# A change to a kernel

A Trainium2 kernel in raw Bass. Each change is traced through the code before it is run; then its result is given, and at the end why.

## The inputs

The reference program's inputs, by name, type and shape:

~~~text
x: float32 [16, 32, 128]
ctx_768: float32 [16, 512, 96]
L0_xattn_W_d2v: float32 [128, 96]
L0_xattn_b_d2v: float32 [128]
L0_xattn_W_img: float32 [128, 128]
L0_xattn_b_img: float32 [128]
L0_xattn_W_txt: float32 [128, 128]
L0_xattn_b_txt: float32 [128]
L0_xattn_W_att0: float32 [64, 128]
L0_xattn_b_att0: float32 [64]
L0_xattn_W_att1: float32 [64, 128]
L0_xattn_b_att1: float32 [64]
L0_xattn_W_f1: float32 [512, 256]
L0_xattn_b_f1: float32 [512]
L0_xattn_W_f2: float32 [128, 512]
L0_xattn_b_f2: float32 [128]
L0_attn_W_q: float32 [128, 128]
L0_attn_W_k: float32 [32, 128]
L0_attn_W_v: float32 [32, 128]
L0_attn_W_o: float32 [128, 128]
L0_ffn_gate_w1: float32 [128, 128]
L0_ffn_gate_b1: float32 [128]
L0_ffn_gate_w2: float32 [8, 128]
L0_ffn_gate_b2: float32 [8]
L0_ffn_W1: float32 [512, 128]
L0_ffn_b1: float32 [512]
L0_ffn_W2: float32 [128, 512]
L0_ffn_b2: float32 [128]
L0_ffn_TW1: float32 [8, 512, 128]
L0_ffn_Tb1: float32 [8, 512]
L0_ffn_TW2: float32 [8, 128, 512]
L0_ffn_Tb2: float32 [8, 128]
L1_xattn_Wq: float32 [128, 128]
L1_xattn_bq: float32 [128]
L1_xattn_Wk: float32 [96, 128]
L1_xattn_bk: float32 [128]
L1_xattn_Wv: float32 [96, 128]
L1_xattn_bv: float32 [128]
L1_xattn_Wo: float32 [128, 128]
L1_xattn_bo: float32 [128]
L1_attn_Wq: float32 [128, 128]
L1_attn_bq: float32 [128]
L1_attn_Wk: float32 [128, 128]
L1_attn_bk: float32 [128]
L1_attn_Wv: float32 [128, 128]
L1_attn_bv: float32 [128]
L1_attn_Wm: float32 [128, 128]
L1_attn_bm: float32 [128]
L1_ffn_w_freq_real: float32 [128, 128]
L1_ffn_w_freq_imag: float32 [128, 128]
L1_ffn_bias: float32 [128]
~~~

## The kernel

This version passes the check below. Parts that the changes do not touch are left out, as marked.

~~~python
import numpy as np
import concourse.bass as bass
from concourse import mybir
from contextlib import ExitStack
B, S, D = 16, 32, 128
P, DC = 512, 96
N = B * S
T = N // 128
CP = B * P
NCH = CP // 512
FF = 512
FC = FF // 128
E = 8
E1 = E + 1
H, HD = 16, 8
R = 4
LN_EPS = 1e-5
HEAD_SCALE = float(HD) ** -0.5
OFFSET = 1152.0
MAGIC = 1.5 * 2.0 ** 23 + 0x6400 + 128
ROUND = 1.5 * 2.0 ** 23
F16_TOP = 2048.0
MAX_FACTOR = 1024.0
MAX_FACTOR_PAIR = float(np.full(2, MAX_FACTOR, np.float16).view(np.float32)[0])
CLIP = 10000.0
X_COLS = {"d2v": (0, 128), "img": (128, 128), "txt": (256, 128), "att0": (384, 64),
          "att1": (448, 64), "f1": (512, 1024), "f2": (1536, 512)}
X_COUNT = [DC * D, D * D, D * D, D * 64, D * 64, 2 * D * FF, FF * D]
A_NAMES = ["q0", "k0", "v0", "o0", "gate1", "wo", "q1", "k1", "v1", "m1", "wr", "wi", "wk", "wv"]
A_COL = {n: 128 * i for i, n in enumerate(A_NAMES)}
A_WQR = 128 * len(A_NAMES)
A_G2 = A_WQR + 512
A_END = A_G2 + E
C_ID, C_COS, C_SIN = 0, 128, 192
C_HM, C_RM, C_MK0, C_MK1 = 256, 260, 264, 392
C_DC, C_DS, C_DCN, C_DSN, C_CNT = 520, 648, 776, 904, 1032
C_END = 1040
K_D2V, K_IMG, K_ATT, K_F1, K_G1, K_Z = 0, 1, 2, 3, 7, 8
K_BK, K_BV, K_BQR = 9, 10, 11
K_Q1, K_K1, K_V1 = 15, 16, 17
K_B1, K_TB1 = 18, 22
K_END = K_TB1 + FC * E
R_TXT, R_A0, R_A1, R_F2, R_BO, R_BM, R_FB, R_B2, R_G2 = (128 * i for i in range(9))
R_BQ = R_G2 + E
R_END = R_BQ + 128
Y_BANK = ((6, 7, 0), (1, 2, 3))
def perceiver(nc, x_in, ctx_in, wx_in, wa_in, w1_in, w2_in, const_in, cols_in, rows_in, factors_in, out):
    f32, bf16, f16 = mybir.dt.float32, mybir.dt.bfloat16, mybir.dt.float16
    ALU, ACT, AX = mybir.AluOpType, mybir.ActivationFunctionType, mybir.AxisListType.X
    ctx = ExitStack()
    with ctx:
        def sb(name, shape, dt=f32):
            return ctx.enter_context(nc.sbuf_tensor(name, shape, dt))
        def sem(name):
            return ctx.enter_context(nc.semaphore(name))
        cx = sb("cx", [128, CP])
        yq = sb("yq", [128, CP])
        big = sb("big", [128, 2, CP])
        w1 = sb("w1", [128, E1 * FF])
        wa = sb("wa", [128, A_END])
        sa = sb("sa", [128, 2048 + B * R * 36])
        tern = sb("tern", [128, 2048], bf16)
        cst = sb("cst", [128, C_END])
        cols = sb("cols", [128, K_END])
        rows = sb("rows", [128, R_END])
        ones = sb("ones", [128, 128])
        identh = sb("identh", [128, 128], f16)
        mparts = sb("mparts", [128, 2, R, 3], f16)
        mrest = sb("mrest", [128, 2, R])
        identb = sb("identb", [128, 128], bf16)
        maskb = sb("maskb", [128, 2, 128], bf16)
        noff = sb("noff", [128, 128], bf16)
        x = sb("x", [128, T, D])
        xn = sb("xn", [128, T, D])
        tmp = sb("tmp", [128, T, D])
        fused = sb("fused", [128, T, D])
        xT = sb("xT", [128, N])
        qTs = sb("qTs", [128, N])
        bn = sb("bn", [128, T, 6])
        mv = sb("mv", [128, T, 2])
        veps = sb("veps", [128, T])
        rstd = sb("rstd", [128, T])
        mhalf = sb("mhalf", [128, T])
        sm = sb("sm", [128, 464])
        diag = sb("diag", [128, 128])
        avg = sb("avg", [128, B])
        avgq = sb("avgq", [128, B])
        avgb = sb("avgb", [128, B], bf16)
        qb = sb("qb", [128, T, D], bf16)
        qT = sb("qT", [128, N], bf16)
        csum = sb("csum", [128, B])
        meanv = sb("meanv", [128, B])
        flags = sb("flags", [128, 2], mybir.dt.int32)
        gbc = sb("gbc", [128, E, B])
        gtok = sb("gtok", [128, T, E])
        mb1 = sb("mb1", [128, FC, B])
        mix = sb("mix", [128, 512])
        lin = sb("lin", [128, 128])
        PS = ctx.enter_context(nc.psum_tensor("PS", [128, 8, 512], f32))
        kv_off = xT[:, 0:128]
        wx = sa[:, 0:2048]
        ft = mix[:, 256:512].rearrange("p (a b) -> p a b", a=2)
        kexp = sa[:, 0:2048].rearrange("p (h n) -> p h n", h=4)
        vexp = sa[:, 2048:].rearrange("p (b r c) -> p b r c", b=B, r=R)
        zz = sa[:, 0:E * N].rearrange("p (e n) -> p e n", e=E)
        work = w1[:, FF:FF + 2048].rearrange("p (r n) -> p r n", r=4)
        wt = w1[:, FF + 2048:FF + 4096].rearrange("p (r n) -> p r n", r=4)
        xrep = w1[:, FF + 2048:FF + 4096]
        nd = w1[:, FF + 2048:FF + 3072].rearrange("p (v n) -> p v n", v=2)
        w2 = yq[:, 0:FC * E1 * D].rearrange("p (c e d) -> p c e d", c=FC, e=E1)
        u = yq[:, FC * E1 * D:FC * E1 * D + FC * N].rearrange("p (c n) -> p c n", c=FC)
        qe = yq[:, 0:4096].bitcast(f16).rearrange("p (r b n) -> p r b n", r=R, b=B)
        pt8 = yq[:, 4096:8192].rearrange("p (s n) -> p s n", s=8)
        pt4 = w1[:, FF:FF + 2048].rearrange("p (s n) -> p s n", s=4)
        tb2 = tern[:, :].bitcast(f32)
        qs16 = tern[:, :].bitcast(f16).rearrange("p (r n) -> p r n", r=R)
        y16 = yq[:, :].bitcast(f16).rearrange("p (n two) -> p n two", two=2)[:, :, 0]
        khl = yq[:, :].bitcast(f16).rearrange("p (two n) -> p two n", two=2)
        kst = big[:, :, :].rearrange("p a n -> p (a n)").bitcast(f16).rearrange("p (r n) -> p r n", r=R)
        ident = cst[:, C_ID:C_ID + 128]
        hm = cst[:, C_HM:C_HM + 4]
        rm = cst[:, C_RM:C_RM + 4]
        M_V, M_G, M_SI, M_INV = 0, 20, 30, 40
        M_ABS, M_WS, M_TH, M_NTH = 50, 58, 66, 74
        M_SC = 82
        M_NMX, M_DEN, M_RD = 96, 104, 112
        M_Z4, M_RD64 = 124, 128
        M_AL, M_BE, M_ES, M_BKS, M_BQS, M_QB = 192, 193, 194, 195, 196, 200
        M_ABC = 204
        M_MX = 208
        M_HM = 224
        M_MAG, M_WA = 250, 251
        M_SAM = 256
        M_BND = 320
        M_LO, M_HI = M_BND + 6, M_BND + 7
        M_NAN = 336
        S_BANK, ST_BANK, M_BANK, O_BANK = (0, 1, 2), (3, 4), 7, (5, 6)
        def s1(i, n=1):
            return sm[:, i:i + n]
        KEYS_AFTER_ROUND = (((2, 2), (3, 3)), ((6, 2), (7, 3), (8, 4), (9, 5)))
        KEYS_IN_FF = ((10, 4), (11, 6), (12, 0), (13, 1), (14, 2), (15, 3))
        VALUES = (tuple((c, c % 4) for c in range(8)),
                  tuple((c, 4 + (c - 8) % 3) for c in range(8, 11)),
                  tuple((c, 5 + c % 2) for c in range(11, NCH)))
        LAG_T, LAG_O, ROWS_AT = 8, 13, 2
        VALUE_STEPS = [(b, r) for b in range(3) for r in range(1, R)][:len(VALUES[2])]
        P_BANK = (4, 6)
        MIX_BANK = (6, 7, 4, 5)
        def pt(i):
            return pt8[:, i % 12, :] if i % 12 < 8 else pt4[:, i % 12 - 8, :]
        def head_queries(r, h):
            return qe[0:96, r, :, 32 * h:32 * h + 32]
        def split_queries(r):
            return qs16[0:96, r, :].rearrange("p (b q) -> p b q", q=S)
        def col(i, n=1):
            return cols[:, i:i + n]
        def row(i, n=128):
            return rows[:, i:i + n]
        def A(name, p=128):
            return wa[0:p, A_COL[name]:A_COL[name] + 128]
        def TW(name):
            c, n = X_COLS[name]
            return tern[:, c:c + n]
        names = ["ld_x", "ld_wx", "ld_wa", "ld_w1", "ld_w2", "ld_cst", "ld_cols", "ld_rows", "ld_tb2", "kst_done",
                 "out_done", "consts", "casts", "wabs", "ws_ps", "ln_veps", "ln_rstd", "ln_out", "gm_diag", "gm_ps",
                 "ternary", "txt_q", "txt_tp", "txt_qT", "txt_ps", "fk_tok", "fk_tp", "fkT",
                 "scale_ready", "f2_scale", "vp_ev", "ft_ok", "ctx_sums", "clip_step", "flag_ok", "nan_ok", "quant_dve", "quant_act", "quant_pool", "ctx_mm", "ctx_ev",
                 "kv_off_ps", "kv_mm", "kv_ev", "sc_ps", "sc_max", "sc_exp", "sc_tp", "sc_tev", "sc_teva", "pv_ps", "pv_read",
                 "f1_in", "f1_tp", "f1_qT", "f1_ps", "f1_ev", "f2_qd", "f2_qa", "f2_ps", "x_up", "x_tile", "x_done", "k_plain", "k_evp",
                 "xt_ps", "xt_ev", "xrep_ok", "qk_ps", "q_ev", "k_evd", "k_eva", "v_ps", "v_ev", "vones", "sa_ps", "sa_sub", "sa_exp",
                 "sa_tp", "sa_tevd", "sa_teva", "sa_pv", "sa_o", "ot_ps", "ot_ev", "wo_ps",
                 "g_ps", "g_relu", "g_x", "g_bc_ps", "z_ready", "u_ps", "u_pre", "u_act", "y_ps", "y_used",
                 "kp_ps", "kp_h", "kp_l", "vp_ps", "bound_in", "bound_ps", "scales_ok", "root_in", "root",
                 "lq_ps", "lq_ev", "lq_low", "lq_e", "lq_e2", "lq_e3", "key_ones", "ls_ps", "ls_max", "ls_parts", "split", "sum_step", "ls_rows_ps", "ls_rows", "lt_raw", "lt_clipped",
                 "lt_ps", "lt_exp", "lo_ps", "den_sum", "nan_marks", "nan_max",
                 "ft_ps", "lin_ps", "lin_ok", "fin_ps", "dve_link", "act_link", "pool_link"]
        s = {n: sem(n) for n in names}
        ld_ws = [sem(f"ld_ws{e}") for e in range(1, E1)]
        ld_ctx = [sem(f"ld_ctx{i}") for i in range(8)]
        block = ctx.enter_context(nc.Block())
        def chunk(c):
            return slice(512 * c, 512 * c + 512)
        def tile(t):
            return slice(128 * t, 128 * t + 128)
        @block.sync
        def _(sp):
            sp.dma_start(x[:, :, :], x_in.rearrange("(t p) d -> p t d", p=128)).then_inc(s["ld_x"], 16)
            sp.dma_start(cst[:, :], const_in).then_inc(s["ld_cst"], 16)
            sp.dma_start(wx, wx_in).then_inc(s["ld_wx"], 16)
            sp.dma_start(cols[:, :], cols_in).then_inc(s["ld_cols"], 16)
            w = CP // 8
            for i in range(8):
                sp.dma_start(cx[0:DC + 1, i * w:(i + 1) * w], ctx_in[:, i * w:(i + 1) * w]).then_inc(ld_ctx[i], 16)
            sp.dma_start(rows[:, :], rows_in[:, 0:R_END]).then_inc(s["ld_rows"], 16)
            sp.dma_start(wa[:, :], wa_in).then_inc(s["ld_wa"], 16)
            sp.dma_start(w1[:, 0:FF], w1_in[:, 0:FF]).then_inc(s["ld_w1"], 16)
            sp.wait_ge(s["f2_ps"], 1)
            sp.dma_start(tb2, rows_in[:, R_END:R_END + E * D]).then_inc(s["ld_tb2"], 16)
            sp.wait_ge(s["pv_ps"], 2 * T)
            sp.dma_start(big[96:99, :, :].rearrange("p a n -> p (a n)"), factors_in).then_inc(s["key_ones"], 16)
            sp.wait_ge(s["kp_h"], NCH)
            sp.wait_ge(s["kp_l"], NCH)
            for r in range(R):
                for part in range(3):
                    sp.dma_start(kst[32 * part:32 * part + 32, r, :],
                                 khl[32 * r:32 * r + 32, part % 2, :]).then_inc(s["kst_done"], 16)
            sp.wait_ge(s["kst_done"], 3 * R * 16)
            sp.dma_start(w2, w2_in.rearrange("p (c e d) -> p c e d", c=FC, e=E1)).then_inc(s["ld_w2"], 16)
            sp.wait_ge(s["sa_pv"], 1)
            for e in range(1, E1):
                sp.dma_start(w1[:, e * FF:(e + 1) * FF], w1_in[:, e * FF:(e + 1) * FF]).then_inc(ld_ws[e - 1], 16)
            for t in range(T):
                sp.wait_ge(s["x_done"], t + 1)
                sp.dma_start(out[128 * t:128 * t + 128, :], x[:, t, :]).then_inc(s["out_done"], 16)
            sp.wait_ge(s["out_done"], 16 * T)
        @block.gpsimd
        def _(pool):
            links = [0]
            def link(ins):
                links[0] += 1
                ins.then_inc(s["pool_link"], 1)
                pool.wait_ge(s["pool_link"], links[0])
            def rstd_of(n):
                pool.wait_ge(s["ln_veps"], n + 1)
                pool.tensor_tensor(rstd[:, :], veps[:, :], mhalf[:, :], ALU.pow).then_inc(s["ln_rstd"], 1)
            pool.memset(mhalf[:, :], -0.5)
            link(pool.memset(sm[:, :], 0.0))
            pool.memset(s1(M_MAG), MAGIC)
            pool.memset(s1(M_QB + 2), 0.5)
            pool.memset(noff[:, :], -OFFSET)
            pool.memset(ones[:, :], 1.0).then_inc(s["consts"], 1)
            rstd_of(0)
            pool.wait_ge(s["ld_cst"], 16)
            pool.tensor_copy(identb[:, :], ident)
            pool.tensor_copy(identh[:, :], ident)
            pool.tensor_copy(maskb[:, :, :], cst[:, C_MK0:C_MK0 + 256].rearrange("p (a b) -> p a b", a=2))\
                .then_inc(s["casts"], 1)
            def quantise(layer, src, pn):
                pool.wait_ge(s["scale_ready"], layer + 1)
                for c in range(1, NCH, 4):
                    pool.tensor_scalar(yq[0:pn, chunk(c)], src[0:pn, chunk(c)], sm[0:pn, M_INV + layer:M_INV + layer + 1],
                                       MAGIC, ALU.mult, ALU.add).then_inc(s["quant_pool"], 1)
            def last_keys_head(k):
                pool.wait_ge(s["k_plain"], k + 1)
                pool.tensor_scalar(kexp[:, 3, :], mix[:, :], hm[:, 3:4], 1.0, ALU.mult, ALU.mult).then_inc(s["k_evp"], 1)
            def value_ones(k):
                for b in range(B):
                    last = pool.tensor_copy(vexp[:, b, :, 32:36], rm.unsqueeze(1).broadcast_to([128, R, 4]))
                last.then_inc(s["vones"], 1)
            quantise(0, cx, DC)
            quantise(1, big[:, 0, :], 128)
            quantise(2, big[:, 0, :], 128)
            pool.wait_ge(s["root_in"], 1)
            pool.tensor_tensor(s1(M_QB + 1), s1(M_QB), s1(M_QB + 2), ALU.pow).then_inc(s["root"], 1)
            value_ones(0)
            rstd_of(1)
            last_keys_head(0)
            rstd_of(2)
            pool.wait_ge(s["u_ps"], FC)
            value_ones(1)
            rstd_of(3)
            for r in range(R):
                pool.wait_ge(s["lq_low"], r + 1)
                pool.tensor_scalar(head_queries(r, 3), split_queries(r), hm[0:96, 3:4], 1.0, ALU.mult, ALU.mult)\
                    .then_inc(s["lq_e3"], 1)
            rstd_of(4)
            last_keys_head(1)
            rstd_of(5)
        @block.scalar
        def _(act):
            links = [0]
            def link(ins):
                links[0] += 1
                ins.then_inc(s["act_link"], 1)
                act.wait_ge(s["act_link"], links[0])
            def affine(o, i, scale=1.0, bias=0.0, func=ACT.Identity, **kw):
                return nc.scalar.activation(o, i, func, bias=bias, scale=scale, **kw)
            act.wait_ge(s["ld_wx"], 16)
            act.wait_ge(s["consts"], 1)
            for n, (c, w) in enumerate(X_COLS.values()):
                last = nc.scalar.activation(big[:, 0, c:c + w], wx[:, c:c + w], ACT.Abs, accum_out=s1(M_ABS + n))
            last.then_inc(s["wabs"], 1)
            def quantise(layer, src, pn):
                act.wait_ge(s["scale_ready"], layer + 1)
                for c in range(3, NCH, 4):
                    affine(yq[0:pn, chunk(c)], src[0:pn, chunk(c)], scale=sm[0:pn, M_INV + layer:M_INV + layer + 1],
                           bias=sm[0:pn, M_MAG:M_MAG + 1]).then_inc(s["quant_act"], 1)
            def ctx_evacuate(layer, bias, with_sum=False):
                for c in range(NCH):
                    act.wait_ge(s["ctx_mm"], NCH * layer + c + 1)
                    kw = {"accum_out": avg[:, c:c + 1]} if with_sum else {}
                    affine(big[:, 0, chunk(c)], PS[:, c % 4, :], scale=s1(M_SC + layer), bias=bias, **kw)\
                        .then_inc(s["ctx_ev"], 1)
            for b in range(B):
                act.wait_ge(ld_ctx[b // 2], 16)
                last = affine(big[0:DC + 1, 1, chunk(b)], cx[0:DC + 1, chunk(b)], accum_out=csum[0:DC + 1, b:b + 1])
            last.then_inc(s["ctx_sums"], 1)
            quantise(0, cx, DC)
            act.wait_ge(s["ld_cols"], 16)
            ctx_evacuate(0, col(K_D2V))
            act.wait_ge(s["ld_wa"], 16)
            nc.scalar.activation(mix[:, 0:128], A("wk"), ACT.Abs)
            nc.scalar.activation(mix[:, 128:256].rearrange("p (r n) -> p r n", r=R),
                                 wa[:, A_WQR:A_WQR + 512].rearrange("p (r n) -> p r n", r=R)[:, :, 0:32],
                                 ACT.Square).then_inc(s["bound_in"], 1)
            act.wait_ge(s["ft_ps"], 1)
            nc.scalar.copy(ft[:, 0, :], PS[:, 4, 0:128])
            affine(ft[:, 1, :], PS[:, 4, 128:256], scale=-1.0).then_inc(s["ft_ok"], 1)
            act.wait_ge(s["txt_tp"], 1)
            nc.scalar.copy(qT[:, :], PS[:, 6, 0:256].bitcast(bf16)).then_inc(s["txt_qT"], 1)
            quantise(1, big[:, 0, :], 128)
            ctx_evacuate(1, col(K_IMG), True)
            act.wait_ge(s["lin_ps"], 1)
            nc.scalar.copy(lin[:, :], PS[:, 6, 384:512]).then_inc(s["lin_ok"], 1)
            quantise(2, big[:, 0, :], 128)
            ctx_evacuate(2, col(K_ATT))
            def key_high(c, bank):
                act.wait_ge(s["kp_ps"], c + 1)
                affine(khl[:, 0, chunk(c)], PS[:, bank, :], scale=s1(M_AL)).then_inc(s["kp_h"], 1)
            act.wait_ge(s["scales_ok"], 1)
            for j in range(2):
                act.wait_ge(s["fk_tp"], j + 1)
                affine(xT[:, :], PS[:, 7, :], scale=float(D) ** -0.5).then_inc(s["fkT"], 1)
                for t in range(T):
                    act.wait_ge(s["sc_max"], T * j + t + 1)
                    if j:
                        act.wait_ge(s["sc_tp"], t + 1)
                    nc.scalar.activation(work[:, t, :], PS[:, t, :], ACT.Exp, bias=s1(M_NMX + t),
                                         accum_out=s1(M_DEN + t)).then_inc(s["sc_exp"], 1)
                for t in range(1, T, 2):
                    act.wait_ge(s["sc_tp"], T * j + t + 1)
                    nc.scalar.copy(wt[:, t, :], PS[:, 4 + t % 2, :]).then_inc(s["sc_teva"], 1)
                    key_high(4 * j + t // 2, t // 2)
                for c, bank in KEYS_AFTER_ROUND[j]:
                    key_high(c, bank)
            act.wait_ge(s["f1_tp"], 1)
            nc.scalar.copy(qT[:, :], PS[:, 6, 0:256].bitcast(bf16)).then_inc(s["f1_qT"], 1)
            for fc in range(FC):
                act.wait_ge(s["f1_ps"], fc + 1)
                affine(work[:, fc, :], PS[:, fc, :], scale=s1(M_SC + 5), bias=col(K_F1 + fc), func=ACT.Relu)\
                    .then_inc(s["f1_ev"], 1)
            for c, bank in KEYS_IN_FF[:2]:
# ... lines 343 to 348 left out
            def context_values(part, step=None):
                for c, bank in VALUES[part] if step is None else VALUES[part][step:step + 1]:
                    act.wait_ge(s["vp_ps"], c + 1)
                    nc.scalar.copy(cx[:, chunk(c)], PS[:, bank, :]).then_inc(s["vp_ev"], 1)
            context_values(0)
            def rows_to_features(n):
                act.wait_ge(s["xt_ps"], n)
                nc.scalar.copy(xT[:, :], PS[:, 7, :]).then_inc(s["xt_ev"], 1)
# ... lines 357 to 361 left out
                def values(half):
                    act.wait_ge(s["v_ps"], 2 * k + half + 1)
                    b0 = 8 * (1 - half)
                    src = PS[:, 4 + b0 // 4:6 + b0 // 4, :].rearrange("p a (b r c) -> p (a b) r c", b=4, r=R)
                    for h in range(4):
                        affine(vexp[:, b0:b0 + 8, :, 8 * h:8 * h + 8], src[:, :, :, 8 * h:8 * h + 8],
                               scale=rm[:, h:h + 1]).then_inc(s["v_ev"], 1)
# ... lines 369 to 416 left out
        def _(dve):
            V = nc.vector
            links = [0]
            def link(ins):
                links[0] += 1
                ins.then_inc(s["dve_link"], 1)
                dve.wait_ge(s["dve_link"], links[0])
# ... lines 424 to 443 left out
                V.tensor_scalar(veps[:, :], mv[:, :, 1], LN_EPS, None, ALU.add).then_inc(s["ln_veps"], 1)
# ... lines 445 to 453 left out
            def maximum_of(i):
                n_gmax[0] += 1
                dve.wait_ge(s["gm_ps"], n_gmax[0])
                link(V.tensor_reduce(s1(M_G + i), PS[:, 7, 0:128], AX, ALU.max))
            def scales_of(i, ws):
                link(V.tensor_scalar(s1(M_SI + i), s1(M_G + i), 1e-8, 1.0 / 127.0, ALU.max, ALU.mult))
                V.tensor_tensor(s1(M_SC + i), s1(ws), s1(M_SI + i), ALU.mult)
                return V.reciprocal(s1(M_INV + i), s1(M_SI + i))
            def global_scale(i, ncols, ws, meanwhile=None):
                if ncols > 1:
                    link(V.tensor_reduce(s1(M_V + 18), s1(M_V, ncols), AX, ALU.max))
                v = s1(M_V + 18) if ncols > 1 else s1(M_V)
                V.tensor_scalar(diag[:, :], ident, v, None, ALU.mult).then_inc(s["gm_diag"], 1)
                if meanwhile is not None:
                    meanwhile()
                maximum_of(i)
                return scales_of(i, ws)
            dve.wait_ge(s["ld_x"], 16)
            dve.wait_ge(s["consts"], 1)
            layer_norm(0, xn)
            link(V.tensor_reduce(s1(M_V), xn[:, :, :].rearrange("p t d -> p (t d)"), AX, ALU.max,
                                 apply_absolute_value=True))
            dve.wait_ge(s["ld_cst"], 16)
            V.tensor_scalar(diag[:, :], ident, s1(M_V), None, ALU.mult).then_inc(s["gm_diag"], 1)
            def ctx_maxima(i0, i1):
                for i in range(i0, i1):
                    w = CP // 8
                    dve.wait_ge(ld_ctx[i], 16)
                    last = V.tensor_reduce(sm[0:DC, M_V + i:M_V + i + 1], cx[0:DC, i * w:(i + 1) * w], AX, ALU.max,
                                           apply_absolute_value=True)
                return last
            def ternary_of(which):
                for n, (c, w) in enumerate(X_COLS.values()):
                    if n in which:
                        last = V.tensor_scalar(tern[:, c:c + w], wx[:, c:c + w], s1(M_NTH + n), None, ALU.is_lt)
                link(last)
                for n, (c, w) in enumerate(X_COLS.values()):
                    if n in which:
                        V.scalar_tensor_tensor(tern[:, c:c + w], wx[:, c:c + w], s1(M_TH + n), tern[:, c:c + w],
                                               ALU.is_gt, ALU.subtract).then_inc(s["ternary"], 1)
# ... lines 494 to 498 left out
            def weight_scales():
                dve.wait_ge(s["ws_ps"], 1)
                link(V.tensor_tensor(s1(M_WS, 7), PS[:, 6, 0:7], cst[:, C_CNT:C_CNT + 7], ALU.mult))
                link(V.tensor_scalar(s1(M_WS, 7), s1(M_WS, 7), 1e-5, None, ALU.max))
                V.tensor_scalar(s1(M_TH, 7), s1(M_WS, 7), 0.5, None, ALU.mult)
                V.tensor_copy(sm[0:64, M_WA:M_WA + 1], sm[0:64, M_WS + 3:M_WS + 4])
                V.tensor_copy(sm[64:128, M_WA:M_WA + 1], sm[64:128, M_WS + 4:M_WS + 5])
                link(V.tensor_scalar(s1(M_NTH, 7), s1(M_WS, 7), -0.5, None, ALU.mult))
                ternary_of((0,))
            for layer in range(3):
                src, pn = (cx, DC) if layer == 0 else (big[:, 0, :], 128)
                if layer:
                    for c in range(NCH):
                        dve.wait_ge(s["ctx_ev"], NCH * (layer - 1) + c + 1)
                        last = V.tensor_reduce(s1(M_V + c), big[:, 0, chunk(c)], AX, ALU.max, apply_absolute_value=True)
                    link(last)
                last = global_scale(layer, 8 if layer == 0 else NCH, (M_WS, M_WS + 1, M_WA)[layer],
                                    weight_scales if layer == 0 else None)
                last.then_inc(s["scale_ready"], 1)
                dve.wait_ge(s["scale_ready"], layer + 1)
                for c in range(0, NCH, 2):
                    V.tensor_scalar(yq[0:pn, chunk(c)], src[0:pn, chunk(c)], sm[0:pn, M_INV + layer:M_INV + layer + 1],
                                    MAGIC, ALU.mult, ALU.add).then_inc(s["quant_dve"], 1)
# ... lines 522 to 526 left out
                elif layer == 1:
# ... lines 528 to 530 left out
                    dve.wait_ge(s["txt_ps"], 1)
                    dve.wait_ge(s["ld_rows"], 16)
                    V.scalar_tensor_tensor(fused[:, :, :], PS[:, 5, :].rearrange("p (t d) -> p t d", t=T), s1(M_SC + 3),
                                           row(R_TXT).unsqueeze(1).broadcast_to([128, T, D]), ALU.mult, ALU.add)
            def bound_step(n):
                if n == 0:
# ... lines 537 to 561 left out
            dve.wait_ge(s["lin_ok"], 1)
            dve.wait_ge(s["ld_cols"], 16)
            for c in range(NCH):
                dve.wait_ge(s["kv_mm"], c + 1)
                V.tensor_tensor(big[:, 1, chunk(c)].rearrange("p (k n) -> p k n", k=4),
                                PS[:, 4 + c % 2, :].rearrange("p (k n) -> p k n", k=4),
                                kv_off.unsqueeze(1).broadcast_to([128, 4, 128]), ALU.add).then_inc(s["kv_ev"], 1)
                if c % 2:
                    bound_step(c // 2)
            def key_low(c, bank):
                dve.wait_ge(s["kp_h"], c + 1)
                V.scalar_tensor_tensor(khl[:, 1, chunk(c)], PS[:, bank, :], s1(M_AL), khl[:, 0, chunk(c)],
                                       ALU.mult, ALU.subtract).then_inc(s["kp_l"], 1)
            for j in range(2):
# ... lines 576 to 587 left out
                dve.wait_ge(s["fk_tok"], j + 1)
                V.scalar_tensor_tensor(fused[:, :, :], row(R_A0 + 128 * j).unsqueeze(1).broadcast_to([128, T, D]), 0.1,
                                       fused[:, :, :], ALU.mult, ALU.add)
                for t in range(0, T, 2):
# ... lines 592 to 612 left out
            for c, bank in ((5, 1),) + KEYS_AFTER_ROUND[1]:
                key_low(c, bank)
            V.tensor_tensor(x[:, :, :], x[:, :, :], row(R_F2).unsqueeze(1).broadcast_to([128, T, D]), ALU.add)
            for fc in range(FC):
                dve.wait_ge(s["f1_ev"], fc + 1)
# ... lines 618 to 632 left out
            pair = xn[:, :, :].rearrange("p t (n two) -> p t n two", two=2)
            cos = cst[:, C_COS:C_COS + 64].unsqueeze(1).broadcast_to([128, T, 64])
            sin = cst[:, C_SIN:C_SIN + 64].unsqueeze(1).broadcast_to([128, T, 64])
            V.tensor_tensor(fused[:, :, 0:64], pair[:, :, :, 0], cos, ALU.mult)
            V.tensor_tensor(tmp[:, :, 0:64], pair[:, :, :, 1], sin, ALU.mult)
# ... lines 638 to 641 left out
            def self_attention(k):
                dve.wait_ge(s["xt_ev"], (1, 4)[k])
                V.tensor_copy(xrep.rearrange("p (b h q) -> p b h q", b=B, h=4),
                              xT[:, :].rearrange("p (b q) -> p b q", q=S).unsqueeze(2).broadcast_to([128, B, 4, S]))\
                    .then_inc(s["xrep_ok"], 1)
                dve.wait_ge(s["qk_ps"], 2 * k + 2)
# ... lines 648 to 652 left out
                for r in range(R):
# ... lines 654 to 657 left out
                    V.tensor_tensor(work[:, r, :].rearrange("p (g n) -> p g n", n=S), sc,
                                    mx.unsqueeze(2).broadcast_to([128, 16, S]), ALU.subtract).then_inc(s["sa_sub"], 1)
                for r in (0, 2):
                    dve.wait_ge(s["sa_tp"], R * k + r + 1)
# ... lines 662 to 667 left out
                for a in range(2):
                    rd = s1(M_RD64 + 32 * a, 32).rearrange("p (g h) -> p g h", h=4).unsqueeze(3)\
                        .broadcast_to([128, 8, 4, HD])
                    last = V.tensor_tensor(tmp[:, 2 * a:2 * a + 2, :].rearrange("p t (r h d) -> p (t r) h d", r=R, h=4),
                                           pv[a][:, :, 0:32].rearrange("p g (h d) -> p g h d", h=4), rd, ALU.mult)
                last.then_inc(s["sa_o"], 1)
            def add_bias(r):
                link(V.tensor_tensor(x[:, :, :], x[:, :, :], row(r).unsqueeze(1).broadcast_to([128, T, D]), ALU.add))
            self_attention(0)
            layer_norm(2, xn, s["ln_out"], (s["wo_ps"], 0))
            dve.wait_ge(s["g_relu"], 1)
            link(V.tensor_reduce(s1(M_HM, 16), fused[:, :, :].rearrange("p t (b q) -> p (t b) q", q=S), AX, ALU.add))
            V.tensor_tensor(mix[:, 0:128].rearrange("p (e b) -> p e b", e=E),
                            wa[:, A_G2:A_G2 + E].unsqueeze(2).broadcast_to([128, E, B]),
                            s1(M_HM, 16).unsqueeze(1).broadcast_to([128, E, B]), ALU.mult).then_inc(s["g_x"], 1)
            dve.wait_ge(s["g_bc_ps"], 1)
            link(V.scalar_tensor_tensor(gbc[:, :, :], PS[:, 1, 0:128].rearrange("p (e b) -> p e b", e=E), 1.0 / S,
                                        row(R_G2, E).unsqueeze(2).broadcast_to([128, E, B]), ALU.mult, ALU.add))
            for e in range(E):
                V.tensor_tensor(zz[:, e, :].rearrange("p (b q) -> p b q", q=S), xT[:, :].rearrange("p (b q) -> p b q", q=S),
                                gbc[:, e, :].unsqueeze(2).broadcast_to([128, B, S]), ALU.mult).then_inc(s["z_ready"], 1)
            be = "p (c b e) -> p c b e"
            link(V.tensor_tensor(mix[:, :].rearrange(be, c=FC, b=B),
                                 gbc[:, :, :].rearrange("p e b -> p b e").unsqueeze(1).broadcast_to([128, FC, B, E]),
                                 col(K_TB1, FC * E).rearrange("p (c e) -> p c e", c=FC).unsqueeze(2)
                                 .broadcast_to([128, FC, B, E]), ALU.mult))
            link(V.tensor_reduce(mb1[:, :, :], mix[:, :].rearrange(be, c=FC, b=B), AX, ALU.add))
            link(V.tensor_tensor(mb1[:, :, :], mb1[:, :, :], col(K_B1, FC).unsqueeze(2).broadcast_to([128, FC, B]), ALU.add))
            te = "p (t e b) -> p t e b"
            link(V.tensor_tensor(mix[:, 0:128].rearrange(te, t=T, e=E),
                                 gbc[:, :, :].rearrange("p e (t b) -> p t e b", t=T),
                                 rm.unsqueeze(1).unsqueeze(1).broadcast_to([128, T, E, 4]), ALU.mult))
            link(V.tensor_reduce(gtok[:, :, :], mix[:, 0:128].rearrange(te, t=T, e=E), AX, ALU.add))
            add_bias(R_B2)
            dve.wait_ge(s["ld_tb2"], 16)
            for e in range(E):
                for t in range(T):
# ... lines 705 to 707 left out
                if e % 2:
                    fc = e // 2
                    dve.wait_ge(s["u_ps"], fc + 1)
                    V.tensor_tensor(u[:, fc, :].rearrange("p (b q) -> p b q", q=S),
                                    PS[:, 2 + fc, :].rearrange("p (b q) -> p b q", q=S),
                                    mb1[:, fc, :].unsqueeze(2).broadcast_to([128, B, S]), ALU.add).then_inc(s["u_pre"], 1)
            for t in range(T):
                for g in range(3):
# ... lines 716 to 740 left out
            def clip(i):
                sc = PS[:, S_BANK[i % 3], :]
                V.tensor_copy(mix[:, :], sc).then_inc(s["clip_step"], 1)
                dve.wait_ge(s["clip_step"], 3 * i + 1)
                V.tensor_tensor(mix[:, :], mix[:, :], mix[:, :], ALU.not_equal).then_inc(s["clip_step"], 1)
                dve.wait_ge(s["clip_step"], 3 * i + 2)
                V.tensor_reduce(s1(M_NAN + 64 + i), mix[:, :], AX, ALU.max)
                V.tensor_scalar(sc, sc, s1(M_LO), s1(M_HI), ALU.max, ALU.min).then_inc(s["clip_step"], 1)
                dve.wait_ge(s["clip_step"], 3 * i + 3)
            def clip_transposed(i):
                dve.wait_ge(s["lt_raw"], i + 1)
                sc = PS[:, ST_BANK[i % 2], :]
                V.tensor_scalar(sc, sc, s1(M_LO), s1(M_HI), ALU.max, ALU.min).then_inc(s["lt_clipped"], 1)
# ... lines 754 to 784 left out
            def sum_denominators(g):
                dve.wait_ge(s["lo_ps"], 2 * g + 2)
                V.tensor_reduce(s1(M_NAN + g), PS[:, O_BANK[g % 2], 256:512], AX, ALU.add).then_inc(s["den_sum"], 1)
# ... lines 788 to 833 left out
            for t in range(T):
                V.copy_predicated(qTs[:, tile(t)].rearrange("p (b q) -> p b q", q=S),
                                  flags[:, 1:2].unsqueeze(2).broadcast_to([128, 4, S]),
                                  meanv[:, 4 * t:4 * t + 4].unsqueeze(2).broadcast_to([128, 4, S]))\
                    .then_inc(s["nan_ok"], 1)
            layer_norm(4, xn, s["ln_out"], (s["wo_ps"], 1))
# ... lines 840 to 849 left out
        def _(pe):
            def mm(o, lhsT, rhs, start=True, stop=True, **kw):
                return nc.tensor.matmul(o, lhsT, rhs, start=start, stop=stop, **kw)
            n_gmax = [0]
            def spread_max():
                n_gmax[0] += 1
                pe.wait_ge(s["gm_diag"], n_gmax[0])
                mm(PS[:, 7, 0:128], ones[:, :], diag[:, :]).then_inc(s["gm_ps"], 1)
            def transpose_rows(bank, src, idm, f=None):
                for t in range(T):
                    o = PS[:, bank, tile(t)] if f is None else PS[:, bank, 0:256].bitcast(bf16)[:, tile(t)]
                    last = nc.tensor.transpose(o, src[:, t, :], idm)
                return last
            pe.wait_ge(s["consts"], 1)
            spread_max()
            pe.wait_ge(s["wabs"], 1)
            mm(PS[:, 6, 0:7], ones[:, :], s1(M_ABS, 7)).then_inc(s["ws_ps"], 1)
            def quantised(layer, c):
                if c % 2 == 0:
                    pe.wait_ge(s["quant_dve"], 8 * layer + c // 2 + 1)
                elif c % 4 == 1:
                    pe.wait_ge(s["quant_pool"], 4 * layer + c // 4 + 1)
                else:
                    pe.wait_ge(s["quant_act"], 4 * layer + c // 4 + 1)
            cosm, sinm = cst[:, C_DC:C_DC + 128], cst[:, C_DS:C_DS + 128]
            cosn, nsinn = cst[:, C_DCN:C_DCN + 128], cst[:, C_DSN:C_DSN + 128]
            att = tern[:, 384:512]
            noff4 = noff[:, :].unsqueeze(1).broadcast_to([128, 4, 128])
            for layer in range(3):
                w = (TW("d2v")[0:DC, :], TW("img"), att)[layer]
                pn = DC if layer == 0 else 128
                if layer == 1:
                    pe.wait_ge(s["ld_wa"], 16)
                    mm(PS[:, 4, 0:128], A("wr"), cosm, stop=False)
                    mm(PS[:, 4, 0:128], A("wi"), sinm, start=False)
# ... lines 885 to 905 left out
                pe.wait_ge(s["ternary"], 5 if layer else 1)
                for c in range(NCH):
                    quantised(layer, c)
                    if NCH * layer + c >= 4:
                        pe.wait_ge(s["ctx_ev"], NCH * layer + c - 3)
                    mm(PS[:, c % 4, :], w, y16[0:pn, chunk(c)], stop=False)
                    mm(PS[:, c % 4, :], w, noff4[0:pn], start=False).then_inc(s["ctx_mm"], 1)
# ... lines 913 to 919 left out
            def keys(c, bank):
                mm(PS[:, bank, :], wk, cx[0:DC + 1, chunk(c)]).then_inc(s["kp_ps"], 1)
            for j in range(2):
                pe.wait_ge(s["fk_tok"], j + 1)
                transpose_rows(7, tmp, ident).then_inc(s["fk_tp"], 1)
                pe.wait_ge(s["fkT"], j + 1)
                pe.wait_ge(s["ctx_ev"], 3 * NCH)
                pe.wait_ge(s["kv_ev"], NCH)
                for t in range(T):
                    if j:
                        pe.wait_ge(s["kp_l"], t + 1)
                    for b in range(4):
                        c = 128 * t + 32 * b
                        last = mm(PS[32 * b:32 * b + 32, t, :], xT[:, c:c + 32], big[:, 0, chunk(4 * t + b)])
                    last.then_inc(s["sc_ps"], 1)
                def transposed(t):
                    pe.wait_ge(s["sc_exp"], T * j + t + 1)
                    if t >= 2:
                        if t % 2:
                            pe.wait_ge(s["sc_teva"], 2 * j + 1)
                        else:
                            pe.wait_ge(s["sc_tev"], 2 * j + 1)
                    for k in range(4):
                        last = nc.tensor.transpose(PS[:, 4 + t % 2, tile(k)], work[:, t, tile(k)], ident)
                    last.then_inc(s["sc_tp"], 1)
                def mixed(t):
# ... lines 946 to 949 left out
                    for k in range(4):
                        for b in range(4):
                            c = 512 * (4 * t + b) + 128 * k + 64 * j
                            last = mm(PS[32 * b:32 * b + 32, MIX_BANK[t], 0:128],
                                      wt[:, t, 128 * k + 32 * b:128 * k + 32 * b + 32],
                                      big[:, 1, c:c + 64].unsqueeze(1).broadcast_to([128, 2, 64]),
                                      start=(k == 0), stop=(k == 3))
                    last.then_inc(s["pv_ps"], 1)
# ... lines 958 to 976 left out
            pe.wait_ge(s["ternary"], 7)
            avg_rows = avgb[:, :].unsqueeze(2).broadcast_to([128, B, S])
            for fc in range(FC):
                pe.wait_ge(s["kp_l"], 6 if fc < 2 else 5 + fc)
# ... lines 981 to 999 left out
            def context_values(part, step=None):
                for n, (c, bank) in enumerate(VALUES[part] if step is None else VALUES[part][step:step + 1]):
                    n += step or 0
                    if part == 0 and c < 4:
                        pe.wait_ge(s["kp_l"], 13 + c)
                    elif n >= (4, 3, 2)[part]:
                        pe.wait_ge(s["vp_ev"], c - (3, 2, 1)[part])
                    for k in range(4):
                        a = 512 * c + 128 * k
                        last = mm(PS[:, bank, tile(k)], cx[0:DC + 1, a:a + 128], wv)
                    last.then_inc(s["vp_ps"], 1)
            context_values(0)
            def rows_to_features(n, src):
                for t in range(T):
                    pe.wait_ge(s["ln_out"], T * (n - 1) + t + 1)
                    last = nc.tensor.transpose(PS[:, 7, tile(t)], src[:, t, :], ident)
                last.then_inc(s["xt_ps"], 1)
            def self_attention(k):
# ... lines 1018 to 1021 left out
                def values(half):
                    for b in range(8 * (1 - half), 8 * (2 - half)):
                        last = mm(PS[:, 4 + b // 4, tile(b % 4)],
                                  xrep[:, tile(b)], A(v))
                    last.then_inc(s["v_ps"], 1)
# ... lines 1027 to 1030 left out
                for r in range(R):
                    mm(PS[:, r, :], identb[:, :], maskb[:, k, :].unsqueeze(1).broadcast_to([128, 4, 128]), stop=False,
                       skip_group_check=True)
                pe.wait_ge(s["q_ev"], k + 1)
# ... lines 1035 to 1075 left out
            def hidden(fc, e):
                return mm(PS[:, 2 + fc, :], w1[:, FF * e + 128 * fc:FF * e + 128 * fc + 128],
                          zz[:, e - 1, :] if e else xT[:, :], start=(e == 0), stop=(e == E))
            pe.wait_ge(s["ld_w1"], 16)
            pe.wait_ge(s["vp_ev"], len(VALUES[0]) + len(VALUES[1]))
            hidden(0, 0)
# ... lines 1082 to 1086 left out
            for fc in range(FC):
# ... lines 1088 to 1092 left out
                last.then_inc(s["u_ps"], 1)
            pe.wait_ge(s["ld_w2"], 16)
            for t in range(T):
                if t >= 2:
# ... lines 1097 to 1110 left out
            def scores(i):
                b, r = i // R, i % R
                if i >= 3:
                    pe.wait_ge(s["ls_max"], i - 2)
                if b == 0:
                    pe.wait_ge(s["lq_ev"], r + 1)
                    pe.wait_ge(s["lq_e"], 2 * r + 2)
                    pe.wait_ge(s["lq_e2"], r + 1)
                    pe.wait_ge(s["lq_e3"], r + 1)
                mm(PS[:, S_BANK[i % 3], :], qe[0:96, r, b, :], kst[0:96, r, chunk(b)]).then_inc(s["ls_ps"], 1)
            def maxima_rows(b):
                pe.wait_ge(s["ls_parts"], b + 1)
                if b >= 1:
                    pe.wait_ge(s["ls_rows"], b)
                for r in range(R):
                    last = mm(PS[96:99, M_BANK, tile(r)], mparts[:, b % 2, r, :], identh[:, :])
                last.then_inc(s["ls_rows_ps"], 1)
# ... lines 1128 to 1132 left out
                def products(p0, p1, start):
                    for k in range(4):
                        last = mm(PS[:, ST_BANK[i % 2], tile(k)], kst[p0:p1, r, 512 * b + 128 * k:512 * b + 128 * k + 128],
                                  qe[p0:p1, r, b, :], start=start and k == 0, skip_group_check=True)
                    return last
                with pe.If(in_bounds == 0):
                    products(0, 96, True).then_inc(s["lt_raw"], 1)
                    pe.wait_ge(s["lt_clipped"], i + 1)
                    products(96, 99, False).then_inc(s["lt_ps"], 1)
                with pe.If(in_bounds != 0):
                    products(0, 99, True).then_inc(s["lt_ps"], 1)
            def outputs(b, k):
                if b % 2 == 0 and b >= 4 and k == 0:
                    pe.wait_ge(s["sum_step"], 6 * (b // 2 - 2) + 4)
                    pe.wait_ge(s["den_sum"], b // 2 - 1)
                if b == 0 and k == 0:
                    pe.wait_ge(s["vp_ev"], NCH)
                if k == 0:
                    pe.wait_ge(s["lt_exp"], R * b + R)
                bank = O_BANK[(b // 2) % 2]
                first = b % 2 == 0 and k == 0
                for r in range(R):
                    v0 = 512 * b + 128 * k + 32 * r
                    mm(PS[32 * r:32 * r + 32, bank, tile(b % 2)], cx[:, v0:v0 + 32],
                       pt(R * b + r)[:, tile(k)], start=first, stop=False, skip_group_check=True)
                for r in range(R):
                    last = mm(PS[32 * r:32 * r + 32, bank, tile(2 + b % 2)], ones[:, 0:32],
                              pt(R * b + r)[:, tile(k)], start=False, stop=(b % 2 == 1 and k == 3),
                              skip_group_check=True)
                if k == 3:
                    last.then_inc(s["lo_ps"], 1)
            pe.wait_ge(s["kst_done"], 3 * R * 16)
            pe.wait_ge(s["key_ones"], 16)
            for n in range(R * B + LAG_O):
                b, r = n // R, n % R
                if n < R * B:
                    scores(n)
                if 0 <= n - LAG_T < R * B:
                    transposed_scores(n - LAG_T)
                if (b, r) in VALUE_STEPS:
                    context_values(2, VALUE_STEPS.index((b, r)))
                if n >= LAG_O:
                    outputs((n - LAG_O) // 4, (n - LAG_O) % 4)
                if r == ROWS_AT and 1 <= b <= B:
                    maxima_rows(b - 1)
            spread_max()
            for t in range(T):
                pe.wait_ge(s["nan_ok"], t + 1)
                mm(PS[:, t, 0:128], qTs[:, tile(t)], A("wo")).then_inc(s["wo_ps"], 1)
            rows_to_features(4, xn)
            self_attention(1)
            rows_to_features(5, xn)
            pe.wait_ge(s["xt_ev"], 5)
            for t in range(T):
                mm(PS[:, t, 0:128], xT[:, tile(t)], lin[:, :]).then_inc(s["fin_ps"], 1)
def _constants():
    c = np.zeros((128, C_END), np.float32)
    p = np.arange(128)
    c[:, C_ID:C_ID + 128] = np.eye(128)
    theta = (1.0 / 10000.0 ** (np.arange(64, dtype=np.float32) / 64)).astype(np.float32)
    ang = (p % S).astype(np.float32)[:, None] * theta[None, :]
    c[:, C_COS:C_COS + 64] = np.cos(ang)
    c[:, C_SIN:C_SIN + 64] = np.sin(ang)
    c[:, C_HM:C_HM + 4] = ((p // HD) % 4)[:, None] == np.arange(4)[None, :]
    c[:, C_RM:C_RM + 4] = (p // 32)[:, None] == np.arange(4)[None, :]
    later = (p % S)[None, :] > (p % S)[:, None]
    c[:, C_MK0:C_MK0 + 128] = later * -1e9
    c[:, C_MK1:C_MK1 + 128] = later * -1e12
    a = 2 * np.pi * ((p[:, None] * p[None, :]) % D) / D
    c[:, C_DC:C_DC + 128], c[:, C_DS:C_DS + 128] = np.cos(a), np.sin(a)
    c[:, C_DCN:C_DCN + 128], c[:, C_DSN:C_DSN + 128] = np.cos(a) / D, -np.sin(a) / D
    c[:, C_CNT:C_CNT + 7] = 1.0 / np.array(X_COUNT)
    return c
def _pad(a, rows=128):
    z = np.zeros((rows, a.shape[1]), np.float32)
    z[:a.shape[0]] = a
    return z
def kernel(**inputs):
    import concourse.bacc as _bacc
    from concourse import mybir as _mybir
    from concourse.bass_utils import run_bass_kernel_spmd as _run
    v = {k: np.asarray(a) for k, a in inputs.items()}
    X, SA0, F0 = "L0_xattn_", "L0_attn_", "L0_ffn_"
    X1, SA1, F1 = "L1_xattn_", "L1_attn_", "L1_ffn_"
    def rep_heads(w):
        return np.repeat(w.reshape(R, 1, HD, D), 4, axis=1).reshape(D, D).T
    wx = np.concatenate([_pad(v[X + "W_d2v"].T), v[X + "W_img"].T, v[X + "W_txt"].T, v[X + "W_att0"].T,
                         v[X + "W_att1"].T, v[X + "W_f1"].T[:128], v[X + "W_f1"].T[128:]]
                        + [v[X + "W_f2"].T[128 * c:128 * c + 128] for c in range(FC)], axis=1)
    wqr = np.tile(v[X1 + "Wq"].reshape(D, R, 1, 32), (1, 1, 4, 1)).reshape(D, 512)
    wa = np.concatenate(
        [v[SA0 + "W_q"].T, rep_heads(v[SA0 + "W_k"]), rep_heads(v[SA0 + "W_v"]), v[SA0 + "W_o"].T,
         v[F0 + "gate_w1"].T, v[X1 + "Wo"], v[SA1 + "Wq"], v[SA1 + "Wk"], v[SA1 + "Wv"], v[SA1 + "Wm"],
         v[F1 + "w_freq_real"], v[F1 + "w_freq_imag"],
         _pad(np.concatenate([v[X1 + "Wk"], v[X1 + "bk"][None]])), _pad(np.concatenate([v[X1 + "Wv"], v[X1 + "bv"][None]])),
         wqr, v[F0 + "gate_w2"].T], axis=1)
    w1 = np.concatenate([v[F0 + "W1"][None], v[F0 + "TW1"]]).transpose(2, 0, 1).reshape(D, E1 * FF)
    w2 = np.concatenate([v[F0 + "W2"][None], v[F0 + "TW2"]])
    w2 = w2.reshape(E1, D, FC, 128).transpose(3, 2, 0, 1).reshape(128, FC * E1 * D)
    tb1 = v[F0 + "Tb1"].reshape(E, FC, 128).transpose(2, 1, 0).reshape(128, FC * E)
    c1 = lambda a: a.reshape(-1, 128).T
    cols = np.concatenate([c1(v[X + "b_d2v"]), c1(v[X + "b_img"]),
                           c1(np.concatenate([v[X + "b_att0"], v[X + "b_att1"]])), c1(v[X + "b_f1"]),
                           c1(v[F0 + "gate_b1"]), np.zeros((128, 3), np.float32),
                           c1(np.tile(v[X1 + "bq"].reshape(R, 1, 32), (1, 4, 1)).reshape(512)),
                           c1(v[SA1 + "bq"]), c1(v[SA1 + "bk"]), c1(v[SA1 + "bv"]), c1(v[F0 + "b1"]), tb1], axis=1)
    assert cols.shape[1] == K_END
    a0, a1 = v[X + "b_att0"], v[X + "b_att1"]
    row = np.concatenate([v[X + "b_txt"], a0, a0, a1, a1, v[X + "b_f2"], v[X1 + "bo"], v[SA1 + "bm"], v[F1 + "bias"],
                          v[F0 + "b2"], v[F0 + "gate_b2"], v[X1 + "bq"], v[F0 + "Tb2"].reshape(-1)])
    assert row.shape[0] == R_END + E * D
    arrays = {
        "x_in": v["x"].reshape(N, D), "ctx_in": np.concatenate([v["ctx_768"].reshape(CP, DC).T, np.ones((1, CP), np.float32)]), "wx_in": wx, "wa_in": wa,
        "w1_in": w1, "w2_in": w2, "const_in": _constants(), "cols_in": cols, "rows_in": np.tile(row[None], (128, 1)),
        "factors_in": np.full((3, 2 * CP), MAX_FACTOR_PAIR, np.float32),
    }
    arrays = {k: np.ascontiguousarray(a) for k, a in arrays.items()}
    nc = _bacc.Bacc("TRN2", target_bir_lowering=False, num_devices=1)
    args = [nc.dram_tensor(k, a.shape, _mybir.dt.float32, kind="ExternalInput").ap() for k, a in arrays.items()]
    args.append(nc.dram_tensor("out", (N, D), _mybir.dt.float32, kind="ExternalOutput").ap())
    perceiver(nc, *args)
    return _run(nc, [arrays], core_ids=[0]).results[0]["out"].reshape(B, S, D)
~~~

## The check

Each version is built for the chip and then run in the instruction-level simulator with its race detector on. The run must end, and the outputs must be finite and agree with the reference within bounds. A version can fail by a data race, a semaphore race, a deadlock, NaN or inf, wrong values, a read of memory that it has not written, or a refusal by the build. The simulator fills memory that was never written with NaN and refuses most reads of bytes that still belong to an earlier tile.

## Change 1, to the kernel above

~~~diff
--- before.py
+++ after.py
@@ -44,7 +44,7 @@
 R_BQ = R_G2 + E
 R_END = R_BQ + 128
 Y_BANK = ((6, 7, 0), (1, 2, 3))
-def perceiver(nc, x_in, ctx_in, wx_in, wa_in, w1_in, w2_in, const_in, cols_in, rows_in, factors_in, out):
+def perceiver(nc, x_in, ctx_in, wx_in, wa_in, w1_in, w2_in, const_in, cols_in, rows_in, out):
     f32, bf16, f16 = mybir.dt.float32, mybir.dt.bfloat16, mybir.dt.float16
     ALU, ACT, AX = mybir.AluOpType, mybir.ActivationFunctionType, mybir.AxisListType.X
     ctx = ExitStack()
@@ -82,6 +82,7 @@
         rstd = sb("rstd", [128, T])
         mhalf = sb("mhalf", [128, T])
         sm = sb("sm", [128, 464])
+        factors = sb("factors", [128, 128])
         diag = sb("diag", [128, 128])
         avg = sb("avg", [128, B])
         avgq = sb("avgq", [128, B])
@@ -161,7 +162,7 @@
         def TW(name):
             c, n = X_COLS[name]
             return tern[:, c:c + n]
-        names = ["ld_x", "ld_wx", "ld_wa", "ld_w1", "ld_w2", "ld_cst", "ld_cols", "ld_rows", "ld_tb2", "kst_done",
+        names = ["ld_x", "factors", "ld_wx", "ld_wa", "ld_w1", "ld_w2", "ld_cst", "ld_cols", "ld_rows", "ld_tb2", "kst_done",
                  "out_done", "consts", "casts", "wabs", "ws_ps", "ln_veps", "ln_rstd", "ln_out", "gm_diag", "gm_ps",
                  "ternary", "txt_q", "txt_tp", "txt_qT", "txt_ps", "fk_tok", "fk_tp", "fkT",
                  "scale_ready", "f2_scale", "vp_ev", "ft_ok", "ctx_sums", "clip_step", "flag_ok", "nan_ok", "quant_dve", "quant_act", "quant_pool", "ctx_mm", "ctx_ev",
@@ -197,7 +198,9 @@
             sp.wait_ge(s["f2_ps"], 1)
             sp.dma_start(tb2, rows_in[:, R_END:R_END + E * D]).then_inc(s["ld_tb2"], 16)
             sp.wait_ge(s["pv_ps"], 2 * T)
-            sp.dma_start(big[96:99, :, :].rearrange("p a n -> p (a n)"), factors_in).then_inc(s["key_ones"], 16)
+            sp.wait_ge(s["factors"], 1)
+            sp.dma_start(big[96:99, :, :].rearrange("p a (k n) -> p (a k) n", n=128),
+                         factors[96:99, :].unsqueeze(1).broadcast_to([3, 8 * NCH, 128])).then_inc(s["key_ones"], 16)
             sp.wait_ge(s["kp_h"], NCH)
             sp.wait_ge(s["kp_l"], NCH)
             for r in range(R):
@@ -229,6 +232,7 @@
             pool.memset(s1(M_QB + 2), 0.5)
             pool.memset(noff[:, :], -OFFSET)
             pool.memset(ones[:, :], 1.0).then_inc(s["consts"], 1)
+            pool.memset(factors[:, :], MAX_FACTOR_PAIR).then_inc(s["factors"], 1)
             rstd_of(0)
             pool.wait_ge(s["ld_cst"], 16)
             pool.tensor_copy(identb[:, :], ident)
@@ -1244,7 +1248,6 @@
     arrays = {
         "x_in": v["x"].reshape(N, D), "ctx_in": np.concatenate([v["ctx_768"].reshape(CP, DC).T, np.ones((1, CP), np.float32)]), "wx_in": wx, "wa_in": wa,
         "w1_in": w1, "w2_in": w2, "const_in": _constants(), "cols_in": cols, "rows_in": np.tile(row[None], (128, 1)),
-        "factors_in": np.full((3, 2 * CP), MAX_FACTOR_PAIR, np.float32),
     }
     arrays = {k: np.ascontiguousarray(a) for k, a in arrays.items()}
     nc = _bacc.Bacc("TRN2", target_bir_lowering=False, num_devices=1)
~~~

### Trace

1. The hunks in order.
   - Signature: `factors_in` is dropped.
   - SBUF: new `factors`, [128, 128] f32, placed between `sm` and `diag`.
   - Names: new semaphore `"factors"`.
   - Sync queue: the DMA into `big[96:99]` takes its source from `factors[96:99, :]` broadcast 8*NCH times, after `wait_ge(s["factors"], 1)`.
   - Pool queue: `memset(factors[:, :], MAX_FACTOR_PAIR)` with an increment of 1, between the `ones` memset and `rstd_of(0)`.
   - Host: the `factors_in` entry leaves `arrays`.

2. Argument order. `args` follows the dict: x_in, ctx_in, wx_in, wa_in, w1_in, w2_in, const_in, cols_in, rows_in, then out. The new signature has the same ten names after `nc`. `factors_in` appears nowhere else in the printed code, so the binding is consistent.

3. Shapes. CP = 16*512 = 8192 and NCH = 16. Destination `big[96:99, :, :]` is [3, 2, 8192]. The rearrange `"p a (k n) -> p (a k) n"` with n=128 gives k = 64, a*k = 128, so [3, 128, 128]. The a stride is 8192 = 64*128, so the merge is uniform. Source: `factors[96:99, :]` is [3, 128], unsqueezed to [3, 1, 128] and broadcast to [3, 8*16 = 128, 128]. The shapes match, with 16384 elements per partition, equal to the old 2*CP.

4. Does the DMA stay legal? Both sides are SBUF f32, with no cast, issued from SP. Partitions come from dim 0 on both sides, 96 to 98, and later dims stay in the row. The Trainium skill's DMA page permits a source that repeats; only a destination must name each element once, and here the step of 128 with runs of 128 does. The slowest dims are 3 and 3, so k = 3 engines. Each gets about 128 descriptors of 512 bytes plus one, far below 65,535.

5. Value. MAX_FACTOR_PAIR is the f32 whose halves are both fp16 1024.0, bits 0x6400, giving 0x64006400. As f32 that is a finite normal number, about 9.5e21. Does a Pool memset preserve it? `float(...)` holds an exactly f32-representable number in Python double, and the memset writes f32, so the bits return as 0x64006400. The f16 view `kst` then reads 1024.0 at every position in rows 96:99, the same bytes the host array delivered.

6. Who writes before the read? The memset covers all 128 partitions of `factors`; its completion raises `factors` to 1, and SP waits for 1 before the DMA. The increment sits on the writing instruction, so write to read is ordered. `factors` is written once and read once, with no later overwrite that could race. The new semaphore has a single increment and a single wait.

7. Pool neighbours. The `ones` memset carries `consts`. Earlier memsets on the queue, mhalf, sm, M_MAG, M_QB+2 and noff, are covered by `consts` as before. The new instruction comes after that increment and touches only its own buffer. `rstd_of(0)` then waits `ln_veps` >= 1 and reads `mhalf`, ordered by the `link` after it. Could the memset hold up a wait cycle? It waits on nothing, so `factors` is raised early, long before `pv_ps` reaches 8.

8. Destination hazards. `pv_ps` >= 2*T = 8 remains in front of the DMA, so prior readers of `big` rows 96:99, the score and mixing matmuls among them, are covered by that same condition. The later side is unchanged: `key_ones` receives 16 and PE waits `key_ones` >= 16 before `products(96, 99, False)` or `products(0, 99, True)`. The three-part `kst_done` copies write rows 0 to 95 only, disjoint from 96:99. Does k = 3 weaken the count? The skill says an HWDGE DMA writes the remaining 16 - k at once, and the full 16 still means all data has landed.

9. Space. The growth is 512 bytes per partition. Large buffers: cx 32768, yq 32768, big 65536, w1 18432, wa (1792+512+8)*4 = 9248, sa (2048+2304)*4 = 17408, tern 4096, cst 4160, cols 54*4 = 216, rows (1160+128)*4 = 5152, ones 512. Sum 190296. Then identh 256, mparts 48, mrest 32, identb 256, maskb 512, noff 256: 191656. x, xn, tmp, fused 8192: 199848. xT, qTs 4096: 203944. bn 96, mv 32, three of 16: 204120. sm 1856: 205976. factors 512: 206488. diag 512, avg, avgq 128, avgb 32: 207160. qb, qT 2048: 209208. csum, meanv 128, flags 8: 209344. gbc 512, gtok 128, mb1 256: 210240. mix 2048, lin 512: 212800.

10. The limit is about 208 KiB. 212800 fits by 192 bytes if nothing is rounded. Does padding consume this? Tensors off a 32-byte multiple are cols (216, +8), mparts (48, +16), veps, rstd, mhalf (+16 each), flags (8, +24), which at 32-byte rounding adds 96: 212896, still under by 96. The cst 4160, rows 5152, wa 9248 and sm 1856 sizes are multiples of 32.

11. Semaphores rise by one. The names list holds roughly 150 to 160, plus 8 `ld_ws` and 8 `ld_ctx`; one more likely fits the 256 on the core, of which some are reserved.

12. Forecast: a pass is expected. The riskiest access is the broadcast SBUF source read by SP, closed by `sp.wait_ge(s["factors"], 1)` on the memset's own increment; the remaining doubt is the SBUF total, within 192 bytes of the limit.

Verdict before the run: it passes the check (chance of passing: 77 in 100).

### Result

The version passed the check. It also gave the right result on a Trainium2 chip.

## Why change 1 passed

A near version failed with a data race:

~~~text
RaceCondition: Serialization hazard (Pool instruction with Q7 core 0 writing SBUF partitions 96-111 then Pool instruction with Q7 core 6 writing SBUF partitions 96-111): the earlier instruction is Pool instruction #11 and engine Pool is only synchronized with Pool instructions through #10 when the current instruction issues; two Q7 cores both reading, or both writing, the same 16 SBUF partitions at the same time can corrupt data and hang the Pool engine (seen on trn2 hardware). Make the Pool engine wait for the earlier instruction's completion before it issues the current one.
Earlier instruction:
[cut]
~~~

From that version to this one:

~~~diff
--- before.py
+++ after.py
@@ -233,6 +233,5 @@
             pool.memset(noff[:, :], -OFFSET)
             pool.memset(ones[:, :], 1.0).then_inc(s["consts"], 1)
-            pool.wait_ge(s["consts"], 1)
-            pool.memset(factors[96:99, :], MAX_FACTOR_PAIR).then_inc(s["factors"], 1)
+            pool.memset(factors[:, :], MAX_FACTOR_PAIR).then_inc(s["factors"], 1)
             rstd_of(0)
             pool.wait_ge(s["ld_cst"], 16)
~~~

The place most likely to break is the Pool queue. The new memset has Pool neighbours with no wait on it: `rstd_of(0)` waits for `ln_veps`, then writes `rstd[:, :]`.

The line that keeps this right is `pool.memset(factors[:, :], MAX_FACTOR_PAIR)`. It starts at partition 0, as the `rstd` write does, so each Q7 core keeps the same 16 partitions in both instructions.

The near version wrote `factors[96:99, :]`. Counted from start partition 96, core 0 writes partitions 96-111, while core 6 writes them in a full-height instruction. The message names exactly this pair of cores. The later instruction is likely the `pow` of `rstd_of(0)`. The near version's `pool.wait_ge(s["consts"], 1)` fits "through #10": it ordered what came before the memset, and nothing made Pool wait for the memset itself.

The rule comes from the message, with cores counted from the operand's start. The skill's GPSIMD page adds that consecutive Pool instructions are no barrier between cores.

The DMA side holds by code: SP waits for `factors` at 1, an increment on the memset itself, and PE waits for `key_ones` at 16.

The trace in hindsight. The forecast was right. Step 6 decided the write-to-read order, and steps 3 to 5 the shapes and bytes. Step 7 said the memset "touches only its own buffer" but never tested which Q7 core serves which partitions, the risk the near version met.
Step 9 is false: "rows (1160+128)*4 = 5152"; R_END is 1160, so 4640, and its "212800" is 212288. Step 10 is false: "fits by 192 bytes"; about 500 remain, and "212896, still under by 96" should be 212384 and about 400. Step 12 repeats "within 192 bytes". Step 11 is false: "roughly 150 to 160"; the list held 134, now 135, and with 16 load semaphores 151.
The result settles the doubt about space. Step 8 rests in part on left-out lines: the calls of `mixed`, which raise `pv_ps`, are not printed, though the change leaves them alone.

To carry over. When a Pool instruction is added, compare its operand's start partition with those of its Pool neighbours: where different Q7 cores would write the same 16 partitions, Pool needs a wait or an explicit drain that covers the earlier instruction's completion, and a semaphore for another engine's reader does not supply that by itself, without a later Pool wait that follows from it.
